# A change to a kernel

A Trainium2 kernel in raw Bass. Each change is traced through the code before it is run; then its result is given, and at the end why.

## The inputs

The reference program's inputs, by name, type and shape:

~~~text
L0_attn_x: float32 [8, 512, 128]
L0_attn_wq: float32 [128, 128]
L0_attn_wk: float32 [128, 128]
L0_attn_wv: float32 [128, 128]
L0_attn_wo: float32 [128, 128]
L0_ffn_Wg: float32 [8, 128]
L0_ffn_W1: float32 [8, 352, 128]
L0_ffn_W2: float32 [8, 128, 352]
L0_ffn_W3: float32 [8, 352, 128]
L1_attn_Wq: float32 [128, 128]
L1_attn_Wk: float32 [128, 128]
L1_attn_Wv: float32 [128, 128]
L1_attn_lambda_params: float32 [4]
L1_attn_g1: float32 [128]
L1_attn_g2: float32 [8]
L1_attn_g3: float32 [128]
L1_attn_W1: float32 [128, 128]
L1_attn_W2: float32 [128, 128]
L1_ffn_router_w: float32 [160, 128]
L1_ffn_expert_bias: float32 [160]
L1_ffn_w_gate: float32 [160, 64, 128]
L1_ffn_w_down: float32 [160, 128, 64]
L1_ffn_w_gate_shared: float32 [64, 128]
L1_ffn_w_down_shared: float32 [128, 64]
~~~

## The kernel

This version passes the check below. Parts that the changes do not touch are left out, as marked.

~~~python
import concourse.bass as bass
from concourse import mybir
from contextlib import ExitStack
import numpy as np
F32 = mybir.dt.float32
BF16 = mybir.dt.bfloat16
I32, U32 = mybir.dt.int32, mybir.dt.uint32
ALU = mybir.AluOpType
ACT = mybir.ActivationFunctionType
AX = mybir.AxisListType
P = 128
D = 128
NB = 8
L = 512
T = L // P
H = 16
HD = D // H
HA = HD + 1
E0, HID0 = 8, 352
U0 = E0 * HID0 // P
E1, INTER = 160, 64
TOPK1 = 8
LAG = 2
RH = 3
TILES = E1 + NB * L * TOPK1 // P
Q = 4
GROUPS = 2 * -(-TILES // (2 * Q * NB))
NG = GROUPS * NB
NJ = NG * Q
# ... lines 30 to 35 left out
PER_BATCH = dict(
# ... lines 37 to 40 left out
    gT0_ready=1, pT0_ready=1, p0_ps=1, x1_ready=1, xn1_ready=1, xn1T_ps=1, xn1T_ready=1, lg1_ps=1,
    lg1a_ready=1, lg1b_ready=1, probs_ready=1, chosen_ready=1, rank_ps=1, ranka_read=1, rankb_read=1, run_ready=1,
    places_ready=1, idx_ready=1,
    g_ps=U0, up_ps=U0, b_ps=U0, silu_ready=U0, hu_ready=U0, hw_ready=U0, down_done=U0 - 1, acc_done=1,
# ... lines 45 to 60 stand in the diff
        self.readers = {}
    def value(self, name, count):
        if self.reg is None:
            return count
        return (self.reg - self.first) * self.sems[name][1] + count
    def next(self, name, by=1):
        self.count[name] += by
        for names in self.readers.values():
            if name in names:
                names.remove(name)
        return self.sems[name][0], self.value(name, self.count[name])
    def lag(self, name, by):
        c = self.count[name] + 1 - by
        return None if c <= 0 and self.reg is None else (self.sems[name][0], self.value(name, c))
    def bank(self, bank):
        return [self.next(n) for n in list(self.readers.pop(bank, []))]
    def loop(self, reg, first):
        self.reg, self.first, self.entry = reg, first, dict(self.count)
    def loop_end(self, trips):
        for n, (_, per) in self.sems.items():
            got = self.count[n] - self.entry[n]
            assert got in (0, per), f"{n}: {got} events in the loop's body, {per} declared"
            self.count[n] += got * (trips - 1)
        self.reg = None
# ... lines 85 to 90 left out
    for at, name in ((0, "qkv0"), (1, "rope"), (3, "qk_T"), (4, "qkT_copy"), (6, "scores_a"), (7, "mask_a"),
                     (9, "scores_b"), (10, "mask_b"), (11, "av"), (12, "o_norm"), (14, "o_T"), (14, "oT_copy")):
        STEPS.setdefault(31 + 13 * t + at, []).append((name, t))
RES = {"res_silu", "res_gate", "res_T", "res_add", "res_norm", "res_r1", "xn1_T", "xn1T_copy", "router1", "probs1",
       "topk1a", "topk1b", "rank", "place_a", "place_b", "place_c", "scatter"}
STEPS1 = {0: [("a1_T", T - 1), "a1T_copy"], 1: ["ffh1", "gelu1", "xg"], 2: ["ffo1", "s1"], 3: ["shared_up"],
          4: ["shared_down"]}
for t in range(T):
    if t:
        STEPS1.setdefault(3 * t + 1, []).append(("mix1c", t - 1))
        STEPS1.setdefault(3 * t + 2, []).append(("a1_T", t - 1))
    for at, name in ((1, "qkv1"), (1, "elu1"), (2, "mix1a"), (3, "mix1b")):
# ... lines 103 to 112 stand in the diff
    with ctx:
        def sb(name, shape, dt=F32):
            return ctx.enter_context(nc.sbuf_tensor(name, shape, dt))
        def dram(name, shape, dt=F32):
            return nc.dram_tensor(name, shape, dt, kind="Internal").ap()
        w1_0, w3_0 = sb("w1_0", [P, U0 * P]), sb("w3_0", [P, U0 * P])
        w2_0 = sb("w2_0", [P, U0, D])
        wg_1 = sb("wg_1", [P, E1 * INTER])
# ... lines 121 to 126 left out
        before, onesb = sb("before", [P, P], BF16), sb("onesb", [P, P], BF16)
# ... lines 128 to 131 left out
        neg_half, pause, ppause = sb("neg_half", [P, H]), sb("pause", [P, 1]), sb("ppause", [P, 1])
        xs, xn0, xn0Tn, xn0T = sb("xs", [P, T, D]), sb("xn0", [P, T, D]), sb("xn0Tn", [P, L]), sb("xn0T", [P, L])
# ... lines 134 to 139 left out
        qkT, qm, att = sb("qkT", [P, 2 * P]), sb("qm", [P, 4, P]), sb("att", [P, 4, 4 * P])
# ... lines 141 to 143 left out
        sT0n, sT0, gT, pT = sb("sT0n", [P, L]), sb("sT0", [P, L]), sb("gT", [P, L]), sb("pT", [P, L])
        hs, hw = sb("hs", [P, 2, L]), sb("hw", [P, RH, L])
        xr, x1n, xn1, xn1Tn = sb("xr", [P, T, D]), sb("x1n", [P, T, D]), sb("xn1", [P, T, D]), sb("xn1Tn", [P, L])
        ms1, r1, r1all, s8, s8all = sb("ms1", [P, T]), sb("r1", [P, T]), sb("r1all", [P, NB, T]), sb("s8", [P, T]), sb("s8all", [P, NB, T])
        pp = sb("pp", [P, 2, T, E1])
        place, pr = pp[:, 0, :, :], pp[:, 1, :, :]
        m8, p8 = sb("m8", [P, T, 8]), sb("p8", [P, T, 8])
        idxy = sb("idxy", [P, NB + 1, T * 8], U32)
        idx = sb("idx", [P, T * 8], U32)
        pr2 = attf[:, 0:T * E1].rearrange("p (t e) -> p t e", t=T)
        chosen = attf[:, T * E1:T * E1 * 3 // 2].bitcast(BF16).rearrange("p (t e) -> p t e", t=T)
        run, runn = sb("run", [P, E1]), sb("runn", [P, E1])
        pages, pagesn, new = sb("pages", [P, E1]), sb("pagesn", [P, E1]), sb("new", [P, E1])
        pagesi, ones1 = sb("pagesi", [P, E1], I32), sb("ones1", [P, E1])
        given = sb("given", [P, E1])
        shift, shiftn, dshift = sb("shift", [P, E1]), sb("shiftn", [P, E1]), sb("dshift", [P, E1])
# ... lines 160 to 167 stand in the diff
        mn1, mxq1, ex1, qk1, v1, qc1 = rA, rB, rr, qk, sb("v1", [P, D]), sb("qc1", [P, D])
        prodA = attf[:, 0:HD * D].rearrange("p (e d h) -> p e d h", e=HD, d=HD)
# ... lines 170 to 183 stand in the diff
        x1_d, s1_d, sh_d = dram("x1_d", (NB, P, T, D)), dram("s1_d", (NB, P, T, D)), dram("sh_d", (NB, P, T, D))
        xn1T_d, pp_d = dram("xn1T_d", (NB, P, L)), dram("pp_d", (NB, P, 2, T, E1))
        ps = {n: ctx.enter_context(nc.psum_tensor(n, [P, 512], F32)) for n in ("G0", "G1", "B", "V", "ACC", "U", "X0", "X1")}
        G, B, V = [ps["G0"], ps["G1"]], ps["B"], ps["V"]
        ACC, U, X0, X1 = ps["ACC"], ps["U"], ps["X0"], ps["X1"]
        sems = {n: (ctx.enter_context(nc.semaphore(n)), LINKS.get(n, per)) for n, per in PER_BATCH.items()}
        sem = {n: s for n, (s, _) in sems.items()}
        loaded = {n: ctx.enter_context(nc.semaphore(f"{n}_loaded")) for n in ("small", "f0", "w1", "zeros", "tab")}
        once = {n: ctx.enter_context(nc.semaphore(n)) for n in ("const_ready", "zero_ready", "coef_in", "coef_exp", "half_in", "half_ps",
# ... lines 193 to 198 left out
        out_v = out.rearrange("(b t p) d -> b p t d", b=NB, p=P)
        block = ctx.enter_context(nc.Block())
        def layer0(seen, fori, f0):
            f0(-1, False, {"pre"})
            f0(0, True, {"pre"})
            f0(1, True, {"res", "pre"})
            f0(2, True, {"res", "pre"})
            with fori(3, NB - 1) as g:
                seen.loop(g, 3)
                f0(g, True, {"res", "pre"})
# ... lines 209 to 222 stand in the diff
        def settled(eng, seen, name, by=1):
            if seen.count[name]:
                eng.wait_ge(sem[name], seen.value(name, seen.count[name]))
            seen.next(name, by)
        @block.sync
        def _(sp):
            seen = Seen(sems)
            def load(dst, src, name):
                sp.dma_start(dst, src).then_inc(sem[name], 16)
            load(xs[:], x_v[0], "x_loaded")
            load(xr[:], x_v[0], "xr_loaded")
            for t, n in small:
                sp.dma_start(t[:], a[n]).then_inc(loaded["small"], 16)
# ... lines 236 to 243 stand in the diff
                if "res" in want:
                    sp.wait_ge(*seen.next("x1_ready"))
                    load(x1_d[b - 1], x1n[:], "x1_stored")
                    if not (isinstance(b, int) and b >= NB):
                        load(xr[:], x_v[b], "xr_loaded")
                if "pre" in want:
                    sp.wait_ge(*seen.next("xn0_ready"))
                    if more_x:
                        load(xs[:], x_v[b + 2], "x_loaded")
                if "res" in want:
                    sp.wait_ge(*seen.next("xn1T_ready"))
                    load(xn1T_d[b - 1], xn1Tn[:], "xn1T_stored")
                    sp.wait_ge(*seen.next("places_ready"))
# ... lines 257 to 261 left out
            with sp.Fori(3, NB - 2) as g:
                seen.loop(g, 3)
                f0(g, True, {"res", "pre"})
                seen.loop_end(NB - 5)
            f0(NB - 2, True, {"res", "pre"}, more_x=False)
            f0(NB - 1, True, {"res"})
            f0(NB, False, {"res"})
# ... lines 269 to 278 stand in the diff
            rows_v = rows.rearrange("(g q p) d -> g p q d", q=Q, p=P)
            def load_rows(n, par):
                done(sp, "xt_ps", n - 2)
                load(xg[:, par, :, :], rows_v[n], f"rows{par}_loaded")
            y_v = y_d.rearrange("(g q p) d -> g p q d", q=Q, p=P)
            def store_y(n, par):
# ... lines 285 to 291 stand in the diff
                        settled(sp, seen, "xg_ready")
                        settled(sp, seen, "sg_ps")
                        load(xin[:], xn1T_d[b], "xin_loaded")
                    load_rows(n, u % 2)
                    if not (isinstance(b, int) and n < LAGY):
                        store_y(n - LAGY, (u - LAGY) % 2)
# ... lines 298 to 322 stand in the diff
            def reuse(bank):
                for s, v in seen.bank(bank):
                    pe.wait_ge(s, v)
            def transposes(bank, src, name):
                for t in range(T):
                    last = nc.tensor.transpose(ps[bank][:, t * P:(t + 1) * P], src(t), ident[:])
                last.then_inc(sem[name], 1)
# ... lines 330 to 334 left out
            def s_router0(t):
                pe.wait_ge(*seen.next("xn0T_ready"))
                reuse("X1")
                for t in range(T):
                    last = nc.tensor.matmul(X1[:, t * E0:(t + 1) * E0], xn0Tn[:, t * P:(t + 1) * P], wr0[:], start=True, stop=True)
                last.then_inc(sem["lg0_ps"], 1)
                seen.readers["X1"] = ["e0_in"]
            def s_cw0_T(t):
# ... lines 343 to 345 left out
                for t in range(T):
                    last = nc.tensor.transpose(xb[0:3 * E0, t * P:(t + 1) * P],
                                               cwp0[:, t, :, :].rearrange("p a e -> p (a e)"), identb[:])
                last.then_inc(sem["cw0T_ps"], 1)
# ... lines 350 to 384 left out
            def s_av(t):
# ... lines 386 to 390 left out
                for h in range(H):
                    last = nc.tensor.matmul(V[:, h * HA:(h + 1) * HA], att[:, h // 4, (h % 4) * P:(h % 4 + 1) * P], vaug[:, h, :],
# ... lines 393 to 415 left out
            def s_router1(t):
# ... lines 417 to 419 left out
                for t in range(T):
                    bank = (X0, V)[t // 2]
                    last = nc.tensor.matmul(bank[:, (t % 2) * E1:(t % 2 + 1) * E1], xn1Tn[:, t * P:(t + 1) * P], wr1[:],
# ... lines 423 to 425 left out
            def s_rank(t):
# ... lines 427 to 434 left out
                for t in range(T):
                    last = nc.tensor.matmul(V[:, 0:E1], onesb[:], chosen[:, t, :], start=(t == 0), stop=(t == T - 1))
# ... lines 437 to 455 left out
            def s_shared_down(t):
                pe.wait_ge(*seen.next("sg_ready"))
                reuse("X1")
                for t in range(T):
                    last = nc.tensor.matmul(X1[:, t * P:(t + 1) * P], sg[0:INTER, t * P:(t + 1) * P], wds[:], start=True, stop=True)
                last.then_inc(sem["sh_ps"], 1)
# ... lines 462 to 467 left out
            def s_ffo1(t):
                pe.wait_ge(*seen.next("gl_ready"))
                reuse("X0")
                for t in range(T):
                    last = nc.tensor.matmul(X0[:, t * P:(t + 1) * P], gl[:, t * P:(t + 1) * P], wf2[:], start=True, stop=True)
                last.then_inc(sem["o1_ps"], 1)
                seen.readers["X0"] = ["s1_ready"]
            steps = {n[2:]: f for n, f in locals().items() if n.startswith("s_")}
            def others(table, u, want):
                for name, t in beside(table, u, want):
                    if name in steps:
                        steps[name](t)
            def f0(b, units, want):
                if isinstance(b, int) and b == 0:
                    pe.wait_ge(loaded["f0"], 48)
                if units:
                    pe.wait_ge(*seen.next("rot_ready"))
                for s in range(4 * (U0 + LAG)):
                    u, part = divmod(s, 4)
                    if units and u < U0 and part == 0:
# ... lines 488 to 490 left out
                        nc.tensor.matmul(G[u % 2][:, :], w1_0[:, u * P:(u + 1) * P], xn0T[:], start=True, stop=True).then_inc(sem["g_ps"], 1)
                        seen.next("g_ps")
                    if units and u < U0 and part == 1:
# ... lines 494 to 496 left out
                        nc.tensor.matmul(U[:, :], w3_0[:, u * P:(u + 1) * P], xn0T[:], start=True, stop=True).then_inc(sem["up_ps"], 1)
# ... lines 498 to 514 left out
            pe.wait_ge(loaded["small"], 16 * len(small))
            pe.wait_ge(once["const_ready"], 1)
            layer0(seen, pe.Fori, f0)
            pe.wait_ge(once["half_in"], 1)
            for bank in ("X0", "X1", "V"):
                reuse(bank)
            for k in range(JB):
                last = nc.tensor.matmul(X0[:, k * P:(k + 1) * P], parj[:, k:k + 1].broadcast_to([P, P]), ident[:], start=True, stop=True)
# ... lines 523 to 533 stand in the diff
                def has(k):
                    return k in stages and not (isinstance(b, int) and b == 0 and u < k)
                if has(0):
                    pe.wait_ge(sem[f"rows{u % 2}_loaded"], (b * (GROUPS // 2) + u // 2 + 1) * 16)
                    done(pe, "xt_ready", n - 1)
                    for q in range(Q):
                        last = nc.tensor.transpose(G[0][:, q * P:(q + 1) * P], xg[:, u % 2, q, :], ident[:])
                    last.then_inc(sem["xt_ps"], 1)
                if has(1):
                    done(pe, "xt_ready", n - 1)
                    done(pe, "gt_ready", n - 2)
                    at = columns(0, n - 1, (E1 - 1) * INTER)
                    for q in range(Q):
                        last = nc.tensor.matmul(B[:, q * INTER:(q + 1) * INTER], xgTt[:, q * P:(q + 1) * P],
                                                wg_1[:, bass.ds(at[q], INTER)], start=True, stop=True)
                    last.then_inc(sem["gt_ps"], 1)
                if has(2):
                    done(pe, "gt_ready", n - 2)
                    done(pe, "ht_ready", n - 3)
                    for q in range(Q):
                        last = nc.tensor.transpose(V[:, q * P:(q + 1) * P], h1d[:, q, :, :].rearrange("p a i -> p (a i)"), ident[:])
                    last.then_inc(sem["ht_ps"], 1)
                if has(3):
                    done(pe, "ht_ready", n - 3)
                    done(pe, "y_ready", n - 4)
                    at = columns(1, n - 3, (E1 // 2 - 1) * D)
                    for q in range(Q):
# ... lines 561 to 575 stand in the diff
            def copy(dst, src, after, name):
                if after:
                    act.wait_ge(*seen.next(after))
                nc.scalar.activation(dst, src, ACT.Copy).then_inc(sem[name], 1)
            def s_xn0T_copy(t):
                settled(act, seen, "rot_ready")
# ... lines 582 to 598 left out
            def s_res_silu(t):
                act.wait_ge(*seen.next("acc_done"))
                nc.scalar.activation(gT[:], ACC[:, :], ACT.Silu).then_inc(sem["gT0_ready"], 1)
# ... lines 602 to 604 left out
            def s_probs1(t):
                act.wait_ge(*seen.next("lg1a_ready"))
                act.wait_ge(*seen.next("lg1b_ready"))
                nc.scalar.activation(pr, place, ACT.Sigmoid).then_inc(sem["probs_ready"], 1)
# ... lines 609 to 613 left out
            def s_shared_up(t):
                act.wait_ge(*seen.next("sg_ps"))
                nc.scalar.activation(sg[0:INTER, :], U[0:INTER, :], ACT.Silu).then_inc(sem["sg_ready"], 1)
            def s_shared_down(t):
                act.wait_ge(*seen.next("sh_ps"))
                settled(act, seen, "sh_stored", 16)
                nc.scalar.activation(shb[:], X1[:, :].rearrange("p (t d) -> p t d", t=T), ACT.Copy).then_inc(sem["sh_ready"], 1)
# ... lines 621 to 626 stand in the diff
            steps = {n[2:]: f for n, f in locals().items() if n.startswith("s_")}
            def others(table, u, want):
                for name, t in beside(table, u, want):
                    if name in steps:
                        steps[name](t)
            def f0(b, units, want):
                for s in range(4 * U0):
                    u, part = divmod(s, 4)
                    if units and part == (1 if s > 4 else 1):
# ... lines 636 to 638 left out
                        nc.scalar.activation(hs[:, u % 2, :], G[u % 2][:, :], ACT.Silu).then_inc(sem["silu_ready"], 1)
# ... lines 640 to 642 left out
            act.wait_ge(once["coef_in"], 2)
            nc.scalar.activation(lw[:, 2:4], lw[:, 0:2], ACT.Exp).then_inc(once["coef_exp"], 1)
            layer0(seen, act.Fori, f0)
            def group(n, b, u, stages):
# ... lines 647 to 652 left out
                if has(1):
                    done(act, "gt_ps", n - 1)
                    done(act, "ht_ps", n - 2)
                    nc.scalar.activation(h1d[:], B[:, 0:Q * INTER].rearrange("p (q i) -> p q i", q=Q).unsqueeze(2)
                                         .broadcast_to([P, Q, 2, INTER]), ACT.Silu).then_inc(sem["gt_ready"], 1)
                if has(3):
                    done(act, "y_ps", n - 3)
                    par = (u - 3) % 2 if u < 10 ** 6 else (n - 3) % 2
                    if not (isinstance(b, int) and b == 0 and u < 5):
# ... lines 662 to 681 stand in the diff
            def rsqrt(v, name="rsq"):
                pool.wait_ge(*seen.next(name + "_in"))
                nc.gpsimd.tensor_tensor(v, v, neg_half[:, 0:v.shape[1]], ALU.pow).then_inc(sem[name + "_ready"], 1)
            def waited(name):
                if seen.count[name]:
                    pool.wait_ge(sem[name], seen.value(name, seen.count[name]))
                seen.next(name)
                nc.gpsimd.tensor_tensor(ppause[:], neg_half[:, 0:1], neg_half[:, 0:1], ALU.mult).then_inc(sem[name], 1)
# ... lines 690 to 695 left out
            def s_scatter(t):
                pool.wait_ge(*seen.next("idx_ready"))
                waited("pool_link")
                for t in range(T):
# ... lines 700 to 711 stand in the diff
                            steps[name](t)
            nc.gpsimd.memset(x1n[:], 0.0).then_inc(once["zero_ready"], 1)
            nc.gpsimd.memset(neg_half[:], -0.5).then_inc(once["neg_ready"], 1)
# ... lines 715 to 740 stand in the diff
            LK = ["dve_link"]
            def link(ins):
                seen.next(LK[0])
# ... lines 744 to 750 stand in the diff
            def ask(ins, name="rsq"):
                ins.then_inc(sem[name + "_in"], 1)
                seen.next(name + "_in")
# ... lines 754 to 763 left out
            def norm_take(src, dst, name):
                take()
                for t in range(T):
                    last = nc.vector.tensor_scalar(dst[:, t, :], src[:, t, :], mv[:, t, 0:1], rs[:, t:t + 1], ALU.subtract, ALU.mult)
                last.then_inc(sem[name], 1)
# ... lines 769 to 781 left out
            def s_exp0(t):
# ... lines 783 to 786 left out
                nc.vector.tensor_tensor(l0[:], lgt, mx0[:].unsqueeze(2).broadcast_to([P, T, E0]), ALU.subtract).then_inc(sem["e0_in"], 1)
# ... lines 788 to 856 left out
            bres = [0]
# ... lines 858 to 925 left out
            def s_place_b(t):
# ... lines 927 to 934 left out
                for i, (bank, done_) in enumerate(((X0, "ranka_read"), (X1, "rankb_read"))):
                    nc.vector.tensor_tensor(place[:, 2 * i:2 * i + 2, :], bank[:, 0:2 * E1].rearrange("p (t e) -> p t e", t=2),
                                            base[:].unsqueeze(1).broadcast_to([P, 2, E1]), ALU.add).then_inc(sem[done_], 1)
# ... lines 938 to 945 left out
                nc.vector.tensor_tensor(place, place, chosen, ALU.mult).then_inc(sem["places_ready"], 1)
            def s_place_c(t):
# ... lines 948 to 954 left out
                nc.vector.tensor_scalar(idx[:], p8f, -1.0, None, ALU.add).then_inc(sem["idx_ready"], 1)
# ... lines 956 to 970 left out
            def s_mix1a(t):
                dve.wait_ge(*seen.next("mx1_ready"))
                dve.wait_ge(*seen.next("ex1_ready"))
                nc.vector.scalar_tensor_tensor(qk1[:], ex1[:], -1.0, mxq1[:], ALU.add, ALU.add).then_inc(sem["k1_ready"], 1)
# ... lines 975 to 995 left out
            def s_mix1b(t):
# ... lines 997 to 1001 left out
                link(nc.vector.scalar_tensor_tensor(sq1[:], a1[:], 1.0, a1[:], ALU.mult, ALU.mult, accum_out=rd1[:]))
                join()
                ask(nc.vector.tensor_scalar(rd1[:], rd1[:], 1.0 / D, RMS_EPS, ALU.mult, ALU.add), "rsq1")
            def s_mix1c(t):
                take("rsq1")
                sqf = sq1[:].rearrange("p h d -> p (h d)")
# ... lines 1008 to 1013 stand in the diff
                nc.vector.tensor_tensor(s1b[:], a1b[:], X0[:, :].rearrange("p (t d) -> p t d", t=T), ALU.add).then_inc(sem["s1_ready"], 1)
            steps = {n[2:]: f for n, f in locals().items() if n.startswith("s_")}
            def others(table, u, want):
                for name, t in beside(table, u, want):
                    if name in steps:
# ... lines 1019 to 1025 stand in the diff
                    dve.wait_ge(*seen.next("cw0T_ready"))
                    settled(dve, seen, "acc_done")
                    link(nc.vector.tensor_copy(cw0T[:], cw0Tn[:]))
                    nc.vector.tensor_copy(xn0T[:], xn0Tn[:]).then_inc(sem["rot_ready"], 1)
                for s in range(4 * U0):
                    u, part = divmod(s, 4)
                    if units and part == 2:
# ... lines 1033 to 1039 left out
                        nc.vector.tensor_tensor(hw[:, u % RH, :], hs[:, u % 2, :], B[:, :], ALU.mult).then_inc(sem["hw_ready"], 1)
                    if units and s == 4:
                        dve.wait_ge(*seen.next("sT0_ready"))
                        if "res" in want:
                            dve.wait_ge(sem["pT0_ready"], seen.value("pT0_ready", seen.count["pT0_ready"] + 1))
# ... lines 1045 to 1050 left out
            dve.wait_ge(loaded["small"], 16 * len(small))
# ... lines 1052 to 1055 left out
            nc.vector.memset(vaug[:], 1.0).then_inc(once["const_ready"], 1)
            lm = lam[:].rearrange("p (a b) -> p a b", b=2)
            nc.vector.tensor_tensor(lw[:, 0:2], lm[:, :, 0], lm[:, :, 1], ALU.mult).then_inc(once["coef_in"], 1)
            link(nc.vector.memset(coef[:], SCALE1))
            nc.vector.tensor_scalar(g2r[:], g2r[:], 1.0 - LAMBDA_INIT, None, ALU.mult).then_inc(once["coef_in"], 1)
            dve.wait_ge(once["coef_exp"], 1)
# ... lines 1062 to 1076 left out
            nc.vector.tensor_scalar(tabi[:, 1, :], hj[:], float(D), None, ALU.mult).then_inc(once["tab_ready"], 1)
            nc.vector.scalar_tensor_tensor(parj[:], hj[:], -2.0, ej[:], ALU.mult, ALU.add).then_inc(once["half_in"], 1)
            dve.wait_ge(once["half_ps"], 1)
            nc.vector.tensor_scalar(half_of, X0[:, :], hid[:, 0:1], None, ALU.is_equal).then_inc(once["half_ready"], 1)
            dve.wait_ge(once["half_ready"], 1)
            dve.wait_ge(sem["scattered"], 16 * T * TOPK1 * NB)
            dve.wait_ge(sem["x1_stored"], 16 * NB)
            dve.wait_ge(sem["xn1T_stored"], 16 * NB)
            dve.wait_ge(sem["pp_stored"], 16 * NB)
            nc.vector.memset(pause[:], 0.0).then_inc(once["phase2"], 1)
            LK[0] = "dve_link2"
            def group(n, b, u):
                if isinstance(b, int) and b == 0 and u < 2:
                    return
                done(dve, "ht_ps", n - 2)
                done(dve, "y_ps", n - 3)
# ... lines 1093 to 1143 stand in the diff
    from concourse import mybir as _mybir
    from concourse.bass_utils import run_bass_kernel_spmd as _run
    i = {k: _np.asarray(v) for k, v in inputs.items()}
    f4 = _np.float32
# ... lines 1148 to 1152 left out
    def rows(v):
# ... lines 1154 to 1168 left out
        "w2_0": tiles(i["L0_ffn_W2"].transpose(0, 2, 1).reshape(-1, D), U0),
# ... lines 1170 to 1205 left out
~~~

## The check

Each version is built for the chip and then run in the instruction-level simulator with its race detector on. The run must end, and the outputs must be finite and agree with the reference within bounds. A version can fail by a data race, a semaphore race, a deadlock, NaN or inf, wrong values, a read of memory that it has not written, or a refusal by the build. The simulator fills memory that was never written with NaN and refuses most reads of bytes that still belong to an earlier tile. The race detector takes semaphore waits and drains, with what follows from them, as order. Queue order serves between TensorE's matmuls and transposes, except in the row-tile case below; on another engine it does not order a compute instruction's write after an earlier compute instruction's read, whatever the distance. It also counts as data races, when nothing orders them, two engines on one PSUM bank and 32-partition quadrant, reads included; two matmuls from different row tiles of one tiling mode into one bank and quadrant; and two Pool instructions in which different Q7 cores both read or both write the same 16 partitions, the cores being counted from each operand's start partition. A wait on an engine's compute instruction covers its earlier compute instructions. Most reads of SBUF or PSUM bytes last written under another tensor's name are refused, padding included.

## Change 1, to the kernel above

~~~diff
--- before.py
+++ after.py
@@ -45,16 +45,16 @@
     xg_ready=1, qkv1_ps=T, mn1_ready=T, mx1_ready=T, ex1_ready=T, v1_ready=T, k1_ready=T, prod1_ready=T, a1_ready=T,
     a1T_ps=T, a1T_ready=1, h1_ps=1, gl_ready=1, o1_ps=1, s1_ready=1, sg_ps=1, sg_ready=1, sh_ps=1, sh_ready=1,
     xt_ps=GROUPS, xt_ready=GROUPS, gt_ps=GROUPS, gt_ready=GROUPS, ht_ps=GROUPS, ht_ready=GROUPS, y_ps=GROUPS, y_ready=GROUPS,
-    idxc_ready=1, w8_ready=1, sum_ready=1, g1_ready=1, out_ready=1, gathered_used=T,
+    idxc_ready=1, w8_ready=2 * T, sum_ready=2, g1_ready=2, out_ready=2, gathered_used=2 * T,
     rsq_in=3 + 0, rsq_ready=3 + 0, rsq1_in=2 * T, rsq1_ready=2 * T,
     x_loaded=16, xr_loaded=16, x1_stored=16, xn1T_stored=16, pp_stored=16, scattered=16 * T * TOPK1,
     xin_loaded=16, s1_stored=16, sh_stored=16, rows0_loaded=16 * GROUPS // 2,
     rows1_loaded=16 * GROUPS // 2, y_stored=16 * GROUPS,
-    ppf_loaded=16, x1f_loaded=16, s1f_loaded=16, shf_loaded=16, gath0=16 * TOPK1 * T // 2, gath1=16 * TOPK1 * T // 2,
-    out_stored=16,
-    dve_link=0, dve_link2=0, dve_link3=0, pool_link=1, pool_link3=T,
+    ppf_loaded=16 * 2 * T, x1f_loaded=32, s1f_loaded=32, shf_loaded=32, gath0=16 * TOPK1 * T, gath1=16 * TOPK1 * T,
+    out_stored=32,
+    dve_link=0, dve_link2=0, dve_link3=0, pool_link=1, pool_link3=2 * T,
 )
-LINKS = dict(dve_link=105, dve_link2=41, dve_link3=42)
+LINKS = dict(dve_link=105, dve_link2=41, dve_link3=124)
 class Seen:
     def __init__(self, sems):
         self.sems, self.count, self.reg, self.first = sems, {n: 0 for n in sems}, None, 0
@@ -103,10 +103,31 @@
         STEPS1.setdefault(3 * t + at, []).append((name, t))
 STEPS1[GROUPS - 1] = [("mix1c", T - 1)]
 LATE = {("a1_T", T - 1), ("a1T_copy", 0), ("ffh1", 0), ("gelu1", 0), ("ffo1", 0), ("s1", 0)}
+FIRST_END = NB // 2
+ENDS = {0: [("load_pp", 0), ("load_pp", 1), ("weigh", 7), ("load_s1", 1), ("end_sum", 1)], 1: [("load_pp", 2), ("end_out", 1), "idxc"],
+        2: [("load_pp", 3), ("store_out", 1)], 5: [("load_rest", 0), ("load_s1", 0)], 8: [], 9: [("end_out", 0)],
+        10: [("store_out", 0)], 12: [("load_rest", 1)]}
+for i, (at, used) in enumerate(((2, 4), (3, 5), (5, 7), (6, 8), (8, 10), (9, 11), (11, 13), (12, None))):
+    ENDS.setdefault(at, []).append(("gather", i))
+    if used:
+        ENDS.setdefault(used, []).append(("weigh", i))
+    if i < T:
+        ENDS.setdefault(used + 1, []).append(("load_pp", T + i))
+ENDS[8].append(("end_sum", 0))
+LATE_END = {("weigh", 7), ("load_s1", 1), ("end_sum", 1), ("end_out", 1), ("store_out", 1)}
+ENDING = {"load_pp", "load_rest", "load_s1", "gather", "weigh", "end_sum", "end_out", "store_out", "idxc"}
+for at, names in ENDS.items():
+    STEPS1.setdefault(at, []).extend(names)
+def kind(name, t):
+    if name in RES:
+        return "res"
+    if name in ENDING:
+        return "late_end" if (name, t) in LATE_END else "end"
+    return "late" if (name, t) in LATE else "pre"
 def beside(table, u, want):
     for s in table.get(u, []):
         name, t = s if isinstance(s, tuple) else (s, 0)
-        if ("res" if name in RES else "late" if (name, t) in LATE else "pre") in want:
+        if kind(name, t) in want:
             yield name, t
 def build(nc, a, out):
     ctx = ExitStack()
@@ -160,8 +181,9 @@
         limit, base, scr = sb("limit", [P, E1]), sb("base", [P, E1]), sb("scr", [P, E1])
         cj, ej, hj, parj = sb("cj", [P, JB]), sb("ej", [P, JB]), sb("hj", [P, JB]), sb("parj", [P, JB])
         hji, tabi = sb("hji", [P, JB], I32), sb("tabi", [P, 2, JB], I32)
+        w2f = w2_0[:].rearrange("p u d -> p (u d)")
         half_of = qm[:].rearrange("p a b -> p (a b)")
-        tabs = hw[0:1, 0:2, :].bitcast(I32)
+        tabs = [w2f[0:1, 2048:2560].bitcast(I32), w3_0[0:1, 2048:2560].bitcast(I32)]
         xin, xgT, r1c = sb("xin", [P, L]), xn0, sb("r1c", [P, T])
         xgT = xn0[:].rearrange("p t d -> p (t d)")
         coef, lw = sb("coef", [P, HD]), sb("lw", [P, 4])
@@ -170,14 +192,15 @@
         prodB = attf[:, HD * D:2 * HD * D].rearrange("p (h d e) -> p h d e", h=H, d=HD)
         kv1, at1, sq1, ss1, rd1, a1 = sb("kv1", [P, HD, HD]), sb("at1", [P, H, HD]), sb("sq1", [P, H, HD]), sb("ss1", [P, H]), sb("rd1", [P, 1]), sb("a1", [P, H, HD])
         a1b, a1T, gl, s1b, sg, shb = xn1, oT, sT0, x1n, pT, xr
-        idxc = idx
+        idxc, s8c = sb("idxc", [P, 2, T * 8], U32), sb("s8c", [P, 2, T])
         xg = w1_0[:, 0:2 * Q * D].rearrange("p (r q d) -> p r q d", r=2, q=Q)
         h1d = w1_0[:, 2 * Q * D:3 * Q * D].rearrange("p (q s i) -> p q s i", q=Q, s=2)
         xgTt, hT, ys = xn0T, xn0Tn, hs
-        y8 = att[:].rearrange("p g c -> p (g c)").rearrange("p (r k d) -> p r k d", r=2, k=8)
-        w8, acc, g1, outs = sb("w8", [P, T, 8]), xs, gT, xn1
-        terms = wg_1[:, 0:T * TOPK1 * E1].rearrange("p (k e) -> p k e", e=E1)
-        x1f, s1f, shf = w3_0[:, 0:T * D].rearrange("p (t d) -> p t d", t=T), x1n, xr
+        y8 = w2f[:, 0:2048].rearrange("p (r k d) -> p r k d", r=2, k=8)
+        terms = hw[:].rearrange("p a b -> p (a b)")[:, 0:TOPK1 * E1].rearrange("p (k e) -> p k e", e=E1)
+        w8, g1 = sb("w8", [P, T, 8]), w1_0[:, 2048:2560]
+        acc = w1_0[:, 1536:2048].rearrange("p (t d) -> p t d", t=T)
+        x1f, s1f, shf, outs = (w3_0[:, i * T * D:(i + 1) * T * D].rearrange("p (t d) -> p t d", t=T) for i in range(4))
         rows = dram("rows", (NJ * P, D))
         y_d = dram("y_rows", (NG * Q * P, D))
         tab_d = dram("tile_table", (2, JB * P), I32)
@@ -209,14 +232,19 @@
                 seen.loop_end(NB - 4)
             f0(NB - 1, True, {"res"})
             f0(NB, False, {"res"})
-        def per_batch(seen, fori, f, first=0):
-            f(0)
-            with fori(1, NB) as b:
+        def layer1_passes(seen, fori, f):
+            f(0, {"pre"})
+            with fori(1, FIRST_END) as b:
                 seen.loop(b, 1)
-                f(b)
-                seen.loop_end(NB - 1)
-        def now(b):
-            return {"pre"} if isinstance(b, int) and b == 0 else {"late", "pre"}
+                f(b, {"pre", "late"})
+                seen.loop_end(FIRST_END - 1)
+            f(FIRST_END, {"pre", "late", "end"})
+            with fori(FIRST_END + 1, NB) as b:
+                seen.loop(b, FIRST_END + 1)
+                f(b, {"pre", "late", "end", "late_end"})
+                seen.loop_end(NB - FIRST_END - 1)
+        def ended(b, half):
+            return (b - FIRST_END) * 2 + half
         def done(eng, name, n):
             if not (isinstance(n, int) and n < 0):
                 eng.wait_ge(sem[name], n + 1)
@@ -236,8 +264,9 @@
             for t, n in ((w1_0, "w1_0"), (w3_0, "w3_0"), (w2_0, "w2_0")):
                 sp.dma_start(t[:], a[n]).then_inc(loaded["f0"], 16)
             sp.wait_ge(once["zero_ready"], 1)
-            sp.dma_start(rows.rearrange("(p j r) d -> p j (r d)", p=P, r=T), x1n[:].rearrange("p t d -> p (t d)").unsqueeze(1).broadcast_to([P, NJ // T, L]))\
-                .then_inc(loaded["zeros"], 16)
+            for r_d in (rows, y_d):
+                sp.dma_start(r_d.rearrange("(p j r) d -> p j (r d)", p=P, r=T), x1n[:].rearrange("p t d -> p (t d)").unsqueeze(1).broadcast_to([P, NJ // T, L]))\
+                    .then_inc(loaded["zeros"], 16)
             for t, n in ((wg_1, "wg_1"), (wd_1, "wd_1"), (wgs, "wgs"), (wds, "wds")):
                 sp.dma_start(t[:], a[n]).then_inc(loaded["w1"], 16)
             def f0(b, units, want, more_x=True):
@@ -269,10 +298,11 @@
             sp.wait_ge(once["tab_ready"], 1)
             sp.dma_start(tab_d.rearrange("f (k p) -> p f k", p=P), tabi[:], allow_slow_non_contiguous=True).then_inc(once["tab_out"], 16)
             sp.wait_ge(once["tab_out"], 16)
-            sp.dma_start(tabs, tab_d.rearrange("f (o j) -> o f j", o=1)).then_inc(loaded["tab"], 16)
-            sp.wait_ge(loaded["tab"], 16)
+            for f in range(2):
+                sp.dma_start(tabs[f], tab_d[f:f + 1, :]).then_inc(loaded["tab"], 16)
+            sp.wait_ge(loaded["tab"], 32)
             sp.wait_ge(sem["scattered"], 16 * T * TOPK1 * NB)
-            sp.wait_ge(loaded["zeros"], 16)
+            sp.wait_ge(loaded["zeros"], 32)
             sp.wait_ge(sem["x1_stored"], 16 * NB)
             sp.wait_ge(sem["xn1T_stored"], 16 * NB)
             sp.wait_ge(sem["pp_stored"], 16 * NB)
@@ -285,7 +315,26 @@
                 done(sp, "y_ready", n)
                 sp.dma_start(y_v[n], ys[:, par, :].rearrange("p (q d) -> p q d", q=Q)).then_inc(once[f"yst{par}"], 16)
             LAGY = 5
-            def layer1(b):
+            def s_load_pp(i, b):
+                if seen.count["ppf_loaded"] >= 16 * T:
+                    sp.wait_ge(*seen.next("w8_ready"))
+                seen.next("ppf_loaded", 16)
+                load(pp[:, :, i % T, :], pp_d[ended(b, i // T)][:, :, i % T, :], "ppf_loaded")
+            def s_load_rest(half, b):
+                load(x1f, x1_d[ended(b, half)], "x1f_loaded")
+                load(shf, sh_d[ended(b, half)], "shf_loaded")
+            def s_load_s1(half, b):
+                sp.wait_ge(sem["s1_stored"], (ended(b, half) + 1) * 16)
+                load(s1f, s1_d[ended(b, half)], "s1f_loaded")
+            def s_store_out(half, b):
+                sp.wait_ge(*seen.next("out_ready"))
+                load(out_v[ended(b, half)], outs, "out_stored")
+            steps = {n[2:]: f for n, f in locals().items() if n.startswith("s_")}
+            def ends(b, u, want):
+                for name, i in beside(STEPS1, u, want):
+                    if name in steps:
+                        steps[name](i, b - 1 if (name, i) in LATE_END else b)
+            def layer1(b, want):
                 for u in range(GROUPS):
                     n = b * GROUPS + u
                     if u == 0:
@@ -298,25 +347,21 @@
                     if u == 6:
                         sp.wait_ge(*seen.next("sh_ready"))
                         load(sh_d[b], shb[:], "sh_stored")
-                    if u == 4 and "late" in now(b):
+                    if u == 4 and "late" in want:
                         sp.wait_ge(*seen.next("s1_ready"))
                         load(s1_d[b - 1], s1b[:], "s1_stored")
-            per_batch(seen, sp.Fori, layer1)
+                    ends(b, u, want)
+            layer1_passes(seen, sp.Fori, layer1)
             for n in range(NG - LAGY, NG):
                 store_y(n, n % 2)
             sp.wait_ge(*seen.next("s1_ready"))
             load(s1_d[NB - 1], s1b[:], "s1_stored")
-            sp.wait_ge(sem["s1_stored"], 16 * NB)
+            for u in range(GROUPS):
+                ends(NB, u, {"late_end"})
+            sp.wait_ge(sem["out_stored"], 16 * NB)
             sp.wait_ge(sem["sh_stored"], 16 * NB)
-            def end(b):
-                load(pp[:], pp_d[b], "ppf_loaded")
-                load(x1f[:], x1_d[b], "x1f_loaded")
-                load(s1f[:], s1_d[b], "s1f_loaded")
-                load(shf[:], sh_d[b], "shf_loaded")
-                sp.wait_ge(*seen.next("out_ready"))
-                load(out_v[b], outs[:], "out_stored")
-            per_batch(seen, sp.Fori, end)
-            sp.wait_ge(sem["out_stored"], 16 * NB)
+            for par in range(2):
+                sp.wait_ge(once[f"yst{par}"], 16 * NG // 2)
         @block.tensor
         def _(pe):
             seen = Seen(sems)
@@ -523,11 +568,11 @@
             last.then_inc(once["half_ps"], 1)
             pe.wait_ge(once["half_ready"], 1)
             pe.wait_ge(loaded["w1"], 64)
-            pe.wait_ge(loaded["tab"], 16)
+            pe.wait_ge(loaded["tab"], 32)
             pe.wait_ge(once["phase2"], 1)
             def columns(field, n, high):
                 _, at = nc.values_load_multi_w_load_instructions(
-                    tabs[0:1, field, bass.ds(n * Q, Q)], engines=[mybir.EngineType.PE], min_val=0, max_val=high,
+                    tabs[field][:, bass.ds(n * Q, Q)], engines=[mybir.EngineType.PE], min_val=0, max_val=high,
                     skip_runtime_bounds_check_because="the table's experts are held below E1")
                 return at
             def group(n, b, u, stages):
@@ -561,15 +606,15 @@
                         last = nc.tensor.matmul(ACC[:, q * P:(q + 1) * P], hT[:, q * P:(q + 1) * P],
                                                 wd_1[:, bass.ds(at[q], D)], start=True, stop=True)
                     last.then_inc(sem["y_ps"], 1)
-            def layer1(b):
+            def layer1(b, want):
                 for u in range(GROUPS):
                     group(b * GROUPS + u, b, u, {0, 1, 2, 3})
-                    others(STEPS1, u, now(b))
-            per_batch(seen, pe.Fori, layer1)
+                    others(STEPS1, u, want)
+            layer1_passes(seen, pe.Fori, layer1)
             for k in range(1, 4):
                 group(NG - 1 + k, NB, 10 ** 6, set(range(k, 4)))
             for u in range(GROUPS):
-                others(STEPS1, u, {"late"})
+                others(STEPS1, u, {"late", "late_end"})
         @block.scalar
         def _(act):
             seen = Seen(sems)
@@ -621,6 +666,9 @@
             def s_a1T_copy(t):
                 act.wait_ge(*seen.next("a1T_ps", T))
                 nc.scalar.activation(a1T[:], X1[:, :], ACT.Copy).then_inc(sem["a1T_ready"], 1)
+            def s_end_sum(half):
+                act.wait_ge(*seen.next("sum_ready"))
+                nc.scalar.activation(g1, acc.rearrange("p t d -> p (t d)"), ACT.Silu).then_inc(sem["g1_ready"], 1)
             def s_gelu1(t):
                 act.wait_ge(*seen.next("h1_ps"))
                 nc.scalar.activation(gl[:], U[:, :], ACT.Gelu).then_inc(sem["gl_ready"], 1)
@@ -662,20 +710,16 @@
                         k = (b * (GROUPS // 2) + (u - 3) // 2) if u < 10 ** 6 else (n - 3) // 2
                         act.wait_ge(once[f"yst{par}"], k * 16)
                     nc.scalar.activation(ys[:, par, :], ACC[:, :], ACT.Copy).then_inc(sem["y_ready"], 1)
-            def layer1(b):
+            def layer1(b, want):
                 for u in range(GROUPS):
                     group(b * GROUPS + u, b, u, {0, 1, 3})
-                    others(STEPS1, u, now(b))
+                    others(STEPS1, u, want)
             act.wait_ge(once["phase2"], 1)
-            per_batch(seen, act.Fori, layer1)
+            layer1_passes(seen, act.Fori, layer1)
             for k in range(1, 4):
                 group(NG - 1 + k, NB, 10 ** 6, {1, 3} if k == 1 else {3})
             for u in range(GROUPS):
-                others(STEPS1, u, {"late"})
-            def end(b):
-                act.wait_ge(*seen.next("sum_ready"))
-                nc.scalar.activation(g1[:], acc[:].rearrange("p t d -> p (t d)"), ACT.Silu).then_inc(sem["g1_ready"], 1)
-            per_batch(seen, act.Fori, end)
+                others(STEPS1, u, {"late", "late_end"})
         @block.gpsimd
         def _(pool):
             seen = Seen(sems)
@@ -700,12 +744,30 @@
                     for k in range(TOPK1):
                         pool.indirect_dma_start(rows, bass.IndirectOffsetOnAxis(ap=idx[:, t * 8 + k:t * 8 + k + 1], axis=0), xn1[:, t, :], None)\
                             .then_inc(sem["scattered"], 16)
+            step_of = [0]
+            def s_gather(i):
+                if i == 0:
+                    pool.wait_ge(*seen.next("idxc_ready"))
+                if i % T == 0:
+                    groups = (E1 + L * TOPK1 // P) // Q + ended(step_of[0], i // T) * (L * TOPK1 // P // Q)
+                    for par in range(2):
+                        pool.wait_ge(once[f"yst{par}"], groups * 8)
+                c = seen.count["gathered_used"] - 1
+                if c > 0 or seen.reg is not None:
+                    pool.wait_ge(sem["gathered_used"], seen.value("gathered_used", c))
+                seen.next("gathered_used")
+                waited("pool_link3")
+                t = i % T
+                for k in range(TOPK1):
+                    pool.indirect_dma_start(y8[:, i % 2, k, :], None, y_d, bass.IndirectOffsetOnAxis(
+                        ap=idxc[:, i // T, t * 8 + k:t * 8 + k + 1], axis=0)).then_inc(sem[f"gath{i % 2}"], 16)
             def s_mix1a(t):
                 rsqrt(ss1[:], "rsq1")
             def s_mix1b(t):
                 rsqrt(rd1[:], "rsq1")
             steps = {n[2:]: f for n, f in locals().items() if n.startswith("s_")}
-            def others(n, table, want):
+            def others(n, table, want, b=0):
+                step_of[0] = b
                 for u in range(n):
                     for name, t in beside(table, u, want):
                         if name in steps:
@@ -715,26 +777,11 @@
             pool.wait_ge(once["neg_ready"], 1)
             def f0(b, units, want):
                 if isinstance(b, int) and b == 1:
-                    pool.wait_ge(loaded["zeros"], 16)
+                    pool.wait_ge(loaded["zeros"], 32)
                 others(4 * U0, STEPS, want)
             layer0(seen, pool.Fori, f0)
             pool.wait_ge(once["phase2"], 1)
-            per_batch(seen, pool.Fori, lambda b: others(GROUPS, STEPS1, now(b)))
-            for par in range(2):
-                pool.wait_ge(once[f"yst{par}"], 16 * NG // 2)
-            def end(b):
-                for t in range(T):
-                    if t == 0:
-                        pool.wait_ge(*seen.next("idxc_ready"))
-                    c = seen.count["gathered_used"] - 1
-                    if c > 0 or seen.reg is not None:
-                        pool.wait_ge(sem["gathered_used"], seen.value("gathered_used", c))
-                    seen.next("gathered_used")
-                    waited("pool_link3")
-                    for k in range(TOPK1):
-                        pool.indirect_dma_start(y8[:, t % 2, k, :], None, y_d, bass.IndirectOffsetOnAxis(ap=idxc[:, t * 8 + k:t * 8 + k + 1], axis=0))\
-                            .then_inc(sem[f"gath{t % 2}"], 16)
-            per_batch(seen, pool.Fori, end)
+            layer1_passes(seen, pool.Fori, lambda b, want: others(GROUPS, STEPS1, want, b))
         @block.vector
         def _(dve):
             seen = Seen(sems)
@@ -744,7 +791,8 @@
                 ins.then_inc(sem[LK[0]], 1)
                 return ins
             def join():
-                dve.wait_ge(sem[LK[0]], seen.value(LK[0], seen.count[LK[0]]))
+                if seen.count[LK[0]]:
+                    dve.wait_ge(sem[LK[0]], seen.value(LK[0], seen.count[LK[0]]))
             def join_alone():
                 join()
                 nc.vector.memset(pause[:], 0.0)
@@ -1008,6 +1056,40 @@
                 link(nc.vector.tensor_scalar(sqf, g3r[:], rd1[:, 0:1], 1.0, ALU.mult, ALU.add))
                 join()
                 nc.vector.tensor_tensor(a1b[:, t, :], a1[:].rearrange("p h d -> p (h d)"), sqf, ALU.mult).then_inc(sem["a1_ready"], 1)
+            def s_idxc(t):
+                link(nc.vector.tensor_copy(s8c[:], s8all[:, bass.ds(ended(bres[0], 0), 2), :]))
+                nc.vector.tensor_copy(idxc[:], idxy[:, bass.ds(ended(bres[0], 0), 2), :]).then_inc(sem["idxc_ready"], 1)
+            def s_weigh(i):
+                t = i % T
+                dve.wait_ge(*seen.next("ppf_loaded", 16))
+                nc.vector.memset(pause[:], 0.0)
+                link(nc.vector.max(p8[:, t, :], place[:, t, :]))
+                join()
+                for k in range(TOPK1):
+                    link(nc.vector.scalar_tensor_tensor(terms[:, k, :], place[:, t, :], p8[:, t, k:k + 1], pr[:, t, :], ALU.is_equal, ALU.mult,
+                                                        accum_out=w8[:, t, k:k + 1]))
+                join()
+                nc.vector.tensor_scalar(w8[:, t, :], w8[:, t, :], s8c[:, i // T, t:t + 1], None, ALU.mult).then_inc(sem["w8_ready"], 1)
+                dve.wait_ge(*seen.next("w8_ready"))
+                dve.wait_ge(*seen.next(f"gath{i % 2}", 16 * TOPK1))
+                y = y8[:, i % 2, :, :]
+                link(nc.vector.tensor_tensor(y, y, w8[:, t, :].unsqueeze(2).broadcast_to([P, 8, D]), ALU.mult))
+                join()
+                nc.vector.tensor_reduce(acc[:, t, :], y.rearrange("p k d -> p d k"), AX.X, ALU.add).then_inc(sem["gathered_used"], 1)
+            def s_end_sum(half):
+                settled_all("gathered_used")
+                dve.wait_ge(*seen.next("shf_loaded", 16))
+                nc.vector.tensor_tensor(acc, acc, shf, ALU.add).then_inc(sem["sum_ready"], 1)
+            def s_end_out(half):
+                dve.wait_ge(*seen.next("g1_ready"))
+                dve.wait_ge(*seen.next("s1f_loaded", 16))
+                link(nc.vector.tensor_tensor(s1f, s1f, g1.rearrange("p (t d) -> p t d", t=T), ALU.mult))
+                join()
+                dve.wait_ge(*seen.next("x1f_loaded", 16))
+                settled(dve, seen, "out_stored", 16)
+                nc.vector.tensor_tensor(outs, x1f, s1f, ALU.add).then_inc(sem["out_ready"], 1)
+            def settled_all(name):
+                dve.wait_ge(*seen.next(name, T))
             def s_s1(t):
                 dve.wait_ge(*seen.next("o1_ps"))
                 settled(dve, seen, "s1_stored", 16)
@@ -1019,7 +1101,7 @@
                         steps[name](t)
             def f0(b, units, want):
                 if isinstance(b, int) and b == 1:
-                    dve.wait_ge(loaded["zeros"], 16)
+                    dve.wait_ge(loaded["zeros"], 32)
                 bres[0] = b - 1
                 if units:
                     dve.wait_ge(*seen.next("xn0T_ready"))
@@ -1093,51 +1175,19 @@
                 nc.vector.tensor_tensor(hT[:].rearrange("p (q r) -> p q r", q=Q), V[:, :].rearrange("p (q r) -> p q r", q=Q),
                                         half_of[:, bass.ds((n - 2) * Q, Q)].unsqueeze(2).broadcast_to([P, Q, P]), ALU.mult)\
                     .then_inc(sem["ht_ready"], 1)
-            def layer1(b):
+            def layer1(b, want):
+                if isinstance(b, int) and b == FIRST_END:
+                    join()
+                    LK[0] = "dve_link3"
                 bres[0] = b
                 for u in range(GROUPS):
                     group(b * GROUPS + u, b, u)
-                    others(STEPS1, u, now(b))
-            per_batch(seen, dve.Fori, layer1)
+                    others(STEPS1, u, want)
+            layer1_passes(seen, dve.Fori, layer1)
             for k in range(1, 3):
                 group(NG - 1 + k, NB, 10 ** 6)
             for u in range(GROUPS):
-                others(STEPS1, u, {"late"})
-            LK[0] = "dve_link3"
-            nc.vector.tensor_copy(idxc[:], idxy[:, 0, :]).then_inc(sem["idxc_ready"], 1)
-            def end(b):
-                dve.wait_ge(*seen.next("ppf_loaded", 16))
-                nc.vector.memset(pause[:], 0.0)
-                for t in range(T):
-                    link(nc.vector.max(p8[:, t, :], place[:, t, :]))
-                join()
-                for t in range(T):
-                    for k in range(TOPK1):
-                        link(nc.vector.scalar_tensor_tensor(terms[:, t * TOPK1 + k, :], place[:, t, :], p8[:, t, k:k + 1], pr[:, t, :], ALU.is_equal, ALU.mult,
-                                                            accum_out=w8[:, t, k:k + 1]))
-                join()
-                link(nc.vector.tensor_tensor(w8[:], w8[:], s8all[:, b, :].unsqueeze(2).broadcast_to([P, T, 8]), ALU.mult))
-                join()
-                for t in range(T):
-                    dve.wait_ge(*seen.next(f"gath{t % 2}", 16 * TOPK1))
-                    if t == T - 1:
-                        dve.wait_ge(sem["gath0"], seen.value("gath0", seen.count["gath0"]))
-                        nc.vector.tensor_copy(idxc[:], idxy[:, b + 1, :]).then_inc(sem["idxc_ready"], 1)
-                    y = y8[:, t % 2, :, :]
-                    link(nc.vector.tensor_tensor(y, y, w8[:, t, :].unsqueeze(2).broadcast_to([P, 8, D]), ALU.mult))
-                    join()
-                    nc.vector.tensor_reduce(acc[:, t, :], y.rearrange("p k d -> p d k"), AX.X, ALU.add).then_inc(sem["gathered_used"], 1)
-                    dve.wait_ge(*seen.next("gathered_used"))
-                dve.wait_ge(*seen.next("shf_loaded", 16))
-                nc.vector.tensor_tensor(acc[:], acc[:], shf[:], ALU.add).then_inc(sem["sum_ready"], 1)
-                dve.wait_ge(*seen.next("g1_ready"))
-                dve.wait_ge(*seen.next("s1f_loaded", 16))
-                link(nc.vector.tensor_tensor(s1f[:], s1f[:], g1[:].rearrange("p (t d) -> p t d", t=T), ALU.mult))
-                join()
-                dve.wait_ge(*seen.next("x1f_loaded", 16))
-                settled(dve, seen, "out_stored", 16)
-                nc.vector.tensor_tensor(outs[:], x1f[:], s1f[:], ALU.add).then_inc(sem["out_ready"], 1)
-            per_batch(seen, dve.Fori, end)
+                others(STEPS1, u, {"late", "late_end"})
 def kernel(**inputs):
     import numpy as _np
     import concourse.bacc as _bacc
~~~

### Trace

1. Hunks in order.
- PER_BATCH/LINKS: per-pass counts become two batches' worth; `dve_link3` goes from 42 to 124.
- Tables: `ENDS` is merged into `STEPS1`, with kinds "end" and "late_end".
- Buffers: `tabs` moves to w2_0/w3_0 columns 2048:2560, `y8` to w2_0, `terms` to hw, `acc`/`g1` to w1_0, x1f/s1f/shf/outs to w3_0; `idxc` and `s8c` are new tensors.
- `layer1_passes` and `ended` replace `per_batch` and `now`.
- SP: y_d is also zeroed, tabs load as two DMAs, end loads and stores run inside the passes, the tail changes.
- PE: new tabs reads, new `want`. ACT: `s_end_sum`. Pool: `s_gather`, which waits on the yst semaphores. DVE: guarded `join`, `s_idxc`, `s_weigh`, `s_end_sum`, `s_end_out`, a link switch at pass 4, a new tail.

2. Constants. TILES = 160 + 256 = 416, GROUPS = 14, NG = 112, NJ = 448, U0 = 22. w1_0, w2_0 and w3_0 have 2816 columns each. In w1_0: xg 0:1024, h1d 1024:1536, acc 1536:2048, g1 2048:2560. In w3_0: four 512-column buffers end at 2048, then the table. In w2_0: y8 takes 2·8·128 = 2048, then the table. terms needs 8·160 = 1280 of hw's 1536. No overlap appears.

3. Do the counts match the declared ones? `dve_link3`: 41 old links + 1 (idxc) + 8 weighs × (1+8+1) = 80 + 2 (end_out) = 124. w8_ready: 7 in pass 4 (weigh 7 is late), then 1+7 = 8 per loop trip. out_ready: 1, then 2 per trip, 7 before the tail. ppf_loaded is 128 per pass = 16·2·4. `loop_end(3)` covers passes 1 to 3 and again 5 to 7. All asserts hold.

4. Are pp slots reused safely? load_pp(4) waits for w8_ready 1, whose producer follows a `join()` on weigh 0's reads. In pass 5, load_pp(0) to load_pp(3) wait for 5, 6, 7 and 8; the 8th comes from weigh 7 at u=0, while load_pp(3) sits at u=2. Closed by `sp.wait_ge(*seen.next("w8_ready"))`.

5. Are acc, g1 and s1f safe? end_sum(0) is at u=8, end_out(0) at u=9 waits on g1_ready, and weigh 4 writes acc at u=10, so ACT's read is over. load_rest(1) at u=12 follows store_out(0) at u=10, which waits on out_ready. load_s1(1) at the next u=0 does too. outs is held by `settled(dve, seen, "out_stored", 16)`. These are ordered.

6. Is idxc overwritten under a gather? s_idxc runs at u=1, after weigh 6 and weigh 7 have waited for both gath totals. s8c's last reader fed w8_ready, which DVE also waited for. y8 slot reuse is held by gathered_used ≥ k−1 for gather k. Gathers on one semaphore are therefore never two in flight from different slots' uses; the DMA rule of full increments is kept.

7. Is y_d complete for a gather? For batch e, groups = 48 + 8e and the wait is groups·8 on each parity. ACT waits for the earlier same-parity store before rewriting ys, so the sums have one meaning. Batch 7 needs 104 groups, asked at pass 7, u=8 (n=106), where SP has issued only through n=101. Pool therefore blocks until SP's u=10 store of n=103. Up to there SP needs load_pp(7) at u=9 (weigh 3, gather 3, earlier), and DVE's first need of Pool's later rsqrt is mix1c(2) at u=10, after group(108). y_ready 103 comes from ACT at u=8. The stall ends by itself.

8. Do the table moves race with layer 0? SP loads tabs after tab_ready, which DVE raises after its layer 0 passes. The end buffers are used after phase2. The zero DMAs share a semaphore and every wait asks for 32; the tab waits ask for the full 32. Scatter and gather index details in omitted lines are not needed here.

9. s1 availability in the loop. load_s1(0) in pass 7 asks s1_stored ≥ 7·16; SP stored s1_d[6] at u=4, before u=5. load_s1(1) with b−1 in pass 7 is batch 5, ≥ 96, stored in pass 6. Neither blocks.

10. Does the same hold in the tail, where late_end belongs to batch 7? SP after the passes runs:
`sp.wait_ge(*seen.next("s1_ready"))`, then `load(s1_d[NB - 1], ...)`, then `ends(NB, u, {"late_end"})`.
SP consumed s1_ready in passes 1 to 7, so this is a wait for ≥ 8. Only afterwards does load_s1(1) wait for s1_stored ≥ 128 and issue the 8th s1f load.
DVE runs `others(STEPS1, u, {"late", "late_end"})` for u = 0, 1, 2, and so on. At u=0: weigh 7, end_sum(1). At u=1: end_out(1), from `1: [("load_pp", 2), ("end_out", 1), "idxc"]`. At u=2: s1, from `2: ["ffo1", "s1"]`.

11. Values. s1f loads before the tail: 1 in pass 4 and 2 in each of 5 to 7, giving 7, so the semaphore is at 112. DVE's end_out(1) executes `dve.wait_ge(*seen.next("s1f_loaded", 16))` for 128. The 8th s1_ready is incremented by DVE's s1 at u=2, behind that wait in DVE's own stream. DVE issued s1_ready once in each of passes 1 to 7, so it stands at 7 and SP's wait for 8 cannot pass.

12. Could another path break it? x1f and shf for half 1 were loaded in pass 7 at u=12, and ACT gives g1_ready after sum_ready, so DVE does reach the s1f wait. No other line loads s1f or raises s1_ready. The load also needs s1_stored ≥ 128, whose last store stands behind that wait and so needs that same s1. The cycle is DVE(end_out 1) → SP(load_s1 1) → DVE(s1), on every schedule. The middle passes escape because their half-1 batch is 1, 3 or 5, whose s1 is older, and because SP issues load_s1(1) there at u=0, before its own wait for s1_ready at u=4.

13. Weighing. Buffer sharing, counts, yst thresholds and link switching close. The tail cycle is certain and nothing met earlier looks faulty. The forecast is that the run goes through the eight passes and then stops with DVE waiting for s1f_loaded 128 and SP for s1_ready 8: a deadlock.

Verdict before the run: it deadlocks (chance of passing: 3 in 100).

### Result

The version deadlocked.

~~~text
DeadlockException: Deadlock detected!
simulate(): machine quiescent with 6 timeline(s) still parked — deadlock:
  Core 0: SP waits for DVE, DVE waits for SP.
  The program has branches, so an instruction said to be still to come may never run.
  Core 0: SP is stuck at I-821 (DMACopy, kernel.py:259): s1_ready (Sem168) is 7 and must be >= 8. DVE I-14356 (TensorTensor, kernel.py:1096) would add 1, but comes 4 instructions after I-14349, where DVE is stuck.
  Core 0: DVE is stuck at I-14349 (TensorTensor, kernel.py:1086): s1f_loaded (Sem205) is 112 and must be >= 128. SP I-823 (DMACopy, kernel.py:259) would add 16, but comes 1 instruction after I-821, where SP is stuck.
  Core 0: PE is stuck at I-14365 (EventSemaphore, just after kernel.py:517): barrier_Pool_Activation_PE_DVE_SP_release (Sem97) is 0 and must be >= 1. PL I-14372 (EventSemaphore) would add 4, but comes 1 instruction after I-14371, where PL is stuck.
  Core 0: PL is stuck at I-14371 (EventSemaphore): barrier_Pool_Activation_PE_DVE_SP_gather (Sem96) is 2 and must be >= 4. SP I-14368 (Drain) would add 1, but comes 6 instructions after I-821, where SP is stuck; 1 more instruction would add to it.
  Core 0: ACT is stuck at I-14363 (EventSemaphore, just after kernel.py:674): barrier_Pool_Activation_PE_DVE_SP_release (Sem97) is 0 and must be >= 1. PL I-14372 (EventSemaphore) would add 4, but comes 1 instruction after I-14371, where PL is stuck.
~~~

## Trying a fix

Steps 10 to 12 found it: I-821 is SP's wait for s1_ready 8 (at 7), I-14349 is DVE's wait for s1f_loaded 128 (at 112). DVE's tail must finish "late" before "late_end"; ACT's must too, since its end_sum otherwise blocks gelu1, which s1 needs.

~~~diff
--- before.py
+++ after.py
@@ -719,6 +719,7 @@
             for k in range(1, 4):
                 group(NG - 1 + k, NB, 10 ** 6, {1, 3} if k == 1 else {3})
-            for u in range(GROUPS):
-                others(STEPS1, u, {"late", "late_end"})
+            for tail in ({"late"}, {"late_end"}):
+                for u in range(GROUPS):
+                    others(STEPS1, u, tail)
         @block.gpsimd
         def _(pool):
@@ -1187,6 +1188,7 @@
             for k in range(1, 3):
                 group(NG - 1 + k, NB, 10 ** 6)
-            for u in range(GROUPS):
-                others(STEPS1, u, {"late", "late_end"})
+            for tail in ({"late"}, {"late_end"}):
+                for u in range(GROUPS):
+                    others(STEPS1, u, tail)
 def kernel(**inputs):
     import numpy as _np
~~~

DVE now raises s1_ready to 8 before end_out(1), so SP stores s1_d[7] and brings s1f_loaded to 128. ACT runs a1T_copy and gelu1 before it waits for sum_ready, so s1 gets o1_ps. No count or buffer changes, and s1b lies apart from the end buffers. PE has no end step. The remaining risk is a value error or race in the new passes that the stop hid; it looks small. Chance of passing: 87 in 100.

The patched version passed the check.

The run confirms that the cycle is gone and that nothing behind it fails the check; the patched version was not run on a chip. The patch cures the fault. It gives up the chance of DVE's `weigh` 7 running before `s1` in the tail. The ACT hunk was not tested alone. Moving `("end_out", 1)` in `ENDS` to u=2, behind `s1`, looks like another place to mend (not run).

## Why change 1 failed

The deciding rule comes from the code: each engine's stream passes a wait only once its semaphore has reached the value, so a wait must not stand before the step on the same engine that its value depends on. Before the change, every end pass came after all `s1` steps. A chip would hang as well; the Trainium skill's page "Debugging Trainium Hangs" names unsatisfiable semaphore waits as a cause.

The trace in hindsight. The forecast was right, and by the real cause. Steps 10 and 11 decided it, and they hold.

Recounted and correct: 124 links, 14 groups, 104 groups for batch 7, and the 7 loads before the tail. The failing run reached the tail, which bears out step 7, that the y_d wait in pass 7 ends. The patched version, with the same buffers and thresholds, supports steps 4 to 6 and 9 under the checker.

The trace did not look at ACT's tail order, where by the code a second cycle appears once DVE alone is reordered. Step 8 set the scatter and gather index details in left-out lines aside, and the stop did not turn on them.

To carry over. When a later stage is moved into a software-pipelined loop, replay the drain after the loop on every engine separately: there the delayed stage may need a result that the same engine's stream issues only further on.
